# A change to a kernel

A Trainium2 kernel in raw Bass for eight cores. Each change is traced through the code before it is run; then its result is given, and at the end why.

## The inputs

From the reference program:

~~~python
kernel_name = 'mk_sandwich_d1_jaxref_r8_0d72cb'
_drawn_inputs = setup_inputs
def setup_inputs(seed: int=0):
    np.random.seed(seed)
    _w = jnp.asarray
    def _L0_attn_setup():
        import jax, jax.numpy as jnp
        import numpy as np
        HEADS = 16
        DIM_HEAD = 64
        key = jax.random.key(seed)
        ks = jax.random.split(key, 5)
        b, n, dim = (4, 256, 128)
        return {'x': jax.random.normal(ks[0], (b, n, dim), dtype=jnp.float32), 'Wq': jax.random.normal(ks[1], (dim, HEADS * DIM_HEAD), dtype=jnp.float32) * dim ** (-0.5), 'Wkv': jax.random.normal(ks[2], (dim, DIM_HEAD), dtype=jnp.float32) * dim ** (-0.5), 'null_kv': jax.random.normal(ks[3], (DIM_HEAD,), dtype=jnp.float32), 'Wout': jax.random.normal(ks[4], (HEADS * DIM_HEAD, dim), dtype=jnp.float32) * (HEADS * DIM_HEAD) ** (-0.5)}
    _L0_attn_in = _L0_attn_setup()
    def _L0_ffn_setup():
        import jax, jax.numpy as jnp
        import numpy as np
        DIM = 128
        HIDDEN = 512
        E = 8
        K = 2
        def _ffn_hidden(h, multiple_of=32):
            h = int(2 * h / 3)
            return multiple_of * ((h + multiple_of - 1) // multiple_of)
        EXP_HID = _ffn_hidden(HIDDEN)
        SH_HID = _ffn_hidden(HIDDEN // 2)
        def _swiglu(t, a, b, c):
            return jax.nn.silu(t @ a) * (t @ c) @ b
        key = jax.random.key(seed)
        ks = jax.random.split(key, 8)
        def xavier(k, shape, fan_in, fan_out):
            lim = np.sqrt(6.0 / (fan_in + fan_out)).astype(np.float32)
            return jax.random.uniform(k, shape, jnp.float32, -lim, lim)
        return {'x': jax.random.normal(ks[0], (2, 256, DIM), jnp.float32), 'gate_w': xavier(ks[1], (E, DIM), DIM, E), 'w1': xavier(ks[2], (E, DIM, EXP_HID), DIM, EXP_HID), 'w2': xavier(ks[3], (E, EXP_HID, DIM), EXP_HID, DIM), 'w3': xavier(ks[4], (E, DIM, EXP_HID), DIM, EXP_HID), 'sw1': xavier(ks[5], (DIM, SH_HID), DIM, SH_HID), 'sw2': xavier(ks[6], (SH_HID, DIM), SH_HID, DIM), 'sw3': xavier(ks[7], (DIM, SH_HID), DIM, SH_HID)}
    _L0_ffn_in = _L0_ffn_setup()
    _d = {'L0_attn_x': _L0_attn_in['x'], 'L0_attn_Wq': _L0_attn_in['Wq'], 'L0_attn_Wkv': _L0_attn_in['Wkv'], 'L0_attn_null_kv': _L0_attn_in['null_kv'], 'L0_attn_Wout': _L0_attn_in['Wout'], 'L0_ffn_gate_w': _L0_ffn_in['gate_w'], 'L0_ffn_w1': _L0_ffn_in['w1'], 'L0_ffn_w2': _L0_ffn_in['w2'], 'L0_ffn_w3': _L0_ffn_in['w3'], 'L0_ffn_sw1': _L0_ffn_in['sw1'], 'L0_ffn_sw2': _L0_ffn_in['sw2'], 'L0_ffn_sw3': _L0_ffn_in['sw3']}
    _x0 = _d['L0_attn_x']
    _d['L0_attn_x'] = jax.random.normal(jax.random.fold_in(jax.random.key(seed), 1), (2, 1024, 128), dtype=_x0.dtype)
    del _x0
    return _d
def setup_inputs(seed=0):
    import zlib
    import numpy as np
    out = dict(_drawn_inputs(seed))
    spreads = {}
    factors = {}
    for name, (base, spread) in spreads.items():
        noise = np.random.default_rng([zlib.crc32(name.encode()), seed]).standard_normal(out[name].shape)
        drawn = base * np.exp(spread * noise) if base else spread * noise
        out[name] = jnp.asarray(drawn.astype(out[name].dtype))
    for name, factor in factors.items():
        out[name] = (out[name] * factor).astype(out[name].dtype)
    return out
~~~

## The kernel

This version passes the check below. Parts that the changes do not touch are left out, as marked.

~~~python
from contextlib import ExitStack
import numpy as np
import concourse.bass as bass
from concourse import mybir
F32 = mybir.dt.float32
F32R = mybir.dt.float32r
BF16 = mybir.dt.bfloat16
ALU = mybir.AluOpType
ACT = mybir.ActivationFunctionType
AX_X = mybir.AxisListType.X
CORES = 8
P = 128
CH = 512
EPS = 1e-5
MASKED = -1.0e38
LOWEST = -3.0e38
def pieces_of_hidden(experts, hid, shared_hid):
    shared = [(c, min(P, shared_hid - c), None) for c in range(0, shared_hid, P)]
    pieces = shared[:1]
    owners = []
    for c in range(0, experts * hid, P):
        owner = (c // hid, (c + P - 1) // hid)
        if owner[0] != owner[1] or owner not in owners:
            owners.append(owner)
        pieces.append((shared_hid + c, P, len(owners) - 1))
    return pieces + shared[1:]
def wide_parts(p, dh, experts, tiles, heads, group):
    def spans(sizes):
        ends = np.cumsum(sizes)
        return [(int(e) - n, int(e)) for e, n in zip(ends, sizes)]
    return spans([p, 2 * dh, experts, 1, tiles]), spans([p, heads * group, 3 * p + 2, heads * tiles])
def gate_patterns(experts, hid):
    patterns = []
    for c in range(0, experts * hid, P):
        owner = (c + np.arange(P)) // hid
        if owner[0] != owner[-1] or not patterns or patterns[-1][-1] != owner[0] or patterns[-1][0] != owner[0]:
            patterns.append(owner)
    return patterns
def sandwich_layer(nc, x_own, x_keys, wq, wide_f, wide_b, wout, w_up, sw2, w2, select, out):
    TOK, D = x_own.shape
    N = x_keys.shape[0]
    DH = 64
    HEADS = wq.shape[1] // DH
    QH = 4
    QUADS = HEADS // QH
    PAIRS = HEADS // 2
    KB = N // P
    STRIDE = N // TOK
    TB = TOK // P
    GQ = P // QH
    E = select.shape[0] - DH
    UNITS_UP = w_up.shape[2]
    SHID = sw2.shape[0]
    HID = w2.shape[0] // E
    K_SCALE = float(DH) ** -0.5
    assert D == P and DH == 64 and N == 2 * CH and TB == 2 and GQ * KB == TOK and KB == 8
    PIECES = pieces_of_hidden(E, HID, SHID)
    NPC = len(PIECES)
    SHARED = [i for i, (_, _, gate) in enumerate(PIECES) if gate is None]
    gated = {i: n for n, i in enumerate(i for i in range(NPC) if i not in SHARED)}
    GATES = select.shape[1]
    COLS = QH * TOK
    HALF = COLS // 2
    ORDER = [[0], [1, 7], [2, 6], [3, 5], [4]]
    BLOCKED = [[(0, 0), (1, 0), (3, 0)], [(2, 0)], [(0, 1), (1, 1)], [(2, 1), (3, 1)], [(4, 1), (6, 1)],
# ... lines 66 to 75 left out
    S, NPB, QB = len(steps), 3, 3
    start.append(S)
    LQ = start[QUADS - 1]
    WEIGH_AT = [(0,), (), (1, 2), (), (3, 4)]
    BLOCK_STEPS = 2
    def total(parts):
        return sum(QH * (t1 - t0) for _, t0, t1 in parts)
    def others(s):
        return [part for part in steps[s][1] if part[0]]
    def first_tile_of(s):
        q, end = steps[s][0], steps[s][1][0][2]
        return next(i for i in range(start[q], start[q + 1]) if steps[i][1][0][0] == 0 and steps[i][1][0][2] == end)
    def edge_groups(s):
        q = steps[s][0]
        if s == start[q + 1] - 1:
            return (KB // 2, KB) if q == QUADS - 1 else (0, KB)
        return (0, KB // 2) if s == LQ + BLOCK_STEPS - 1 else None
# ... lines 93 to 111 left out
    U = len(units)
    SLOTS = 1 + max(u[3] for u in units)
    MB = 3
    FIRST_FILL = {1: ["max"] * 3, 2: ["max"] * 5, 3: ["max"] * 5 + ["q"], 4: ["max"] * 1, 5: ["mt"]}
    WARM = (24, 3, 3, 8)
    FILL = {0: ["max"] * 4, 1: ["max"] * 4 + ["q"], 2: ["max"] * 5, 3: ["max", "den", "mt"], 4: []}
# ... lines 118 to 121 left out
        for pos, kinds in (FILL if q else FIRST_FILL).items():
# ... lines 123 to 135 left out
    HALF_UNITS, TURN_AT = sum(u[0] < KB // 2 for u in units), 7
# ... lines 137 to 139 left out
        for pos, made in sorted(fill_of(q).items()):
# ... lines 141 to 143 left out
    KEYS_AT_A_TIME = ((0, KB // 4), (KB // 4, KB // 2), (KB // 2, KB))
    NORM_ENGINE = ["dve", "dve", "act", "dve"] * 2
    NORM_NO = [NORM_ENGINE[:t + 1].count(engine) for t, engine in enumerate(NORM_ENGINE)]
    NCHUNK = 8
    CW = UNITS_UP // NCHUNK
    assert CW * NCHUNK == UNITS_UP
    with ExitStack() as ctx:
        def sb(name, shape, dt=F32):
            return ctx.enter_context(nc.sbuf_tensor(name, shape, dt))
        def sem(name):
            return ctx.enter_context(nc.semaphore(name))
# ... lines 155 to 172 left out
        q_split = sb("q_split", [P, QB, COLS], F32R)
        q_hi = sb("q_hi", [P, 2, COLS], F32R)
# ... lines 175 to 195 left out
        NRAW = 4
        wu_raw = sb("wu_raw", [P, NRAW, 2, CW])
        wu_hi, wu_lo = sb("wu_hi", [P, 2, UNITS_UP], F32R), sb("wu_lo", [P, 2, UNITS_UP], F32R)
        down_w = sb("down_w", [P, NPC, D])
# ... lines 200 to 202 left out
        BEHIND = min(NPC - 1, early_pieces.shape[1] - NPC)
        assert BEHIND + keys_pieces.shape[1] >= NPC and all(rows == P for _, rows, _ in PIECES[:-1])
        def down_low_part(i0, i1):
            return early_pieces[:, NPC + i0:NPC + i1, :] if i1 <= BEHIND else keys_pieces[:, i0 - BEHIND:i1 - BEHIND, :]
        NH, NHS = NPB * COLS // TOK, 2 * COLS // TOK
        hidden_hi, hidden_lo = [part[:, 0:2].rearrange("p q (c n) -> p (q c) n", n=TOK) for part in (q_hi, q_split)]
        down_sb = sb("down_sb", [P, TOK])
        silu_sb = xk_sb[:].rearrange("p t d -> p (t d)")[:, 0:3 * TOK].rearrange("p (i n) -> p i n", n=TOK)
        hidden = probs[:].rearrange("p s (c n) -> p (s c) n", n=TOK)
        result = sb("result", [P, TB, D])
        scores = ctx.enter_context(nc.psum_tensor("scores", [P, 2, 2, CH], F32))
        o_ps = ctx.enter_context(nc.psum_tensor("o_ps", [P, CH], F32))
        misc = ctx.enter_context(nc.psum_tensor("misc", [P, MB, CH], F32))
# ... lines 216 to 222 left out
        var_ready, sqrt_done, norm_done = sem("var_ready"), sem("sqrt_done"), sem("norm_done")
        rstd_ready, shift_ready, norm_act = sem("rstd_ready"), sem("shift_ready"), sem("norm_act")
        wout_centered, squared = sem("wout_centered"), sem("squared")
        x1_ready, x1_done = sem("x1_ready"), sem("x1_done")
        x_summed, mean_ready = sem("x_summed"), sem("mean_ready")
        eps_ready, tables_set = sem("eps_ready"), sem("tables_set")
        turned, t_high, t_low = sem("turned"), sem("t_high"), sem("t_low")
        consts_ready, weights_high, weights_low = sem("consts_ready"), sem("weights_high"), sem("weights_low")
        kv_filled, kv_high, kv_copied, kv_low = sem("kv_filled"), sem("kv_high"), sem("kv_copied"), sem("kv_low")
        v_turned, v_copied = sem("v_turned"), sem("v_copied")
        minus_ready, q_left = sem("minus_ready"), sem("q_left")
        q_filled, q_high, q_copied, q_low = sem("q_filled"), sem("q_high"), sem("q_copied"), sem("q_low")
        unit_filled, unit_max, m_ready = sem("unit_filled"), sem("unit_max"), sem("m_ready")
        mt_filled, rows_ready, rows_cleared = sem("mt_filled"), sem("rows_ready"), sem("rows_cleared")
        scores_ready, probs_ready, edge_ready = sem("scores_ready"), sem("probs_ready"), sem("edge_ready")
        av_done, o_copied, summed, sums_ready = sem("av_done"), sem("o_copied"), sem("summed"), sem("sums_ready")
        den_filled, den_turned, inv_small = sem("den_filled"), sem("den_turned"), sem("inv_small")
        inv_ready, o_done, proj_filled = sem("inv_ready"), sem("o_done"), sem("proj_filled")
        up_high, up_low = sem("up_high"), sem("up_low")
        logits_filled, logits_shifted, exp_done = sem("logits_filled"), sem("logits_shifted"), sem("exp_done")
        comb_ready, comb_turned, comb_high, comb_low = (sem("comb_ready"), sem("comb_turned"), sem("comb_high"),
                                                        sem("comb_low"))
        wide_filled, wide_copied = sem("wide_filled"), sem("wide_copied")
        down_high, down_low, hidden_high, hidden_low = (sem("down_high"), sem("down_low"), sem("hidden_high"),
                                                        sem("hidden_low"))
# ... lines 248 to 252 left out
        KV_BANKS, V_BANKS = (scores[:, 1, 1, :], o_ps[:]), (o_ps[:], scores[0:KB, 1, 1, 0:DH])
        O_LAST, DEN_LAST = [misc[:, use_no[kind, QUADS - 1, i] % MB, :] for kind, i in (("o", 1), ("den", 0))]
        O_BANKS = (o_ps[:], O_LAST)
        PROJ_BANKS = (misc[:, use_no["proj", QUADS - 1, 0] % MB, :], scores[:, 0, 0, :])
        TURN_BANKS = [scores[:, 1, t, 0:P] for t in range(TB)]
        LOGIT_BANK, WIDE_BANKS = DEN_LAST, (PROJ_BANKS[0], O_LAST)
        DOWN_BANK = o_ps[:, 0:TOK]
        END_BANKS = (DEN_LAST[:, 0:D], PROJ_BANKS[0][:, 0:D])
        def step_cols(s):
            return scores[:, s % 2, :, :].rearrange("p b n -> p (b n)")
        def query_bank(q):
            return misc[:, use_no["q", q, 0] % MB, :] if q else scores[:, 1, 0, :]
        def queries_of(part, q, odd):
            return part[:, q % QB, :].rearrange("p (g r a n) -> p r a g n", g=KB, r=2, n=GQ)[:, odd]
        def rounded_queries(q):
            return q_split if q else q_hi
        def pairs_of(bank):
            return bank.rearrange("p (a g n) -> p a g n", a=QH // 2, g=KB)
        def parity_of(part, odd):
            return part.rearrange("p (g r n) -> p g r n", r=2, n=GQ * QH // 2)[:, :, odd]
        def own_tokens(part):
            return part.rearrange("p (k n) -> p k n", k=KB)[:, :, 0:GQ]
        def up_bank(i):
            bank = O_LAST
            if i != UP_BANKS:
                n = i - (i > UP_BANKS)
                bank = scores[:, n // 2 % 2, n % 2, :]
            return bank.rearrange("p (m n) -> p m n", m=2)
        def chunk(c):
            return slice(c * CW, (c + 1) * CW)
        HIGH_AT = {1: (0, 1), 3: (2,), 4: (3,), 7: (4,), 9: (5,), 12: (6,), 14: (7,)}
        LOW_ON_POOL = {3: 2, 5: 3, 8: 4, 10: 5}
        LOW_FIRST = 2
        COPY_AT = 2
        UP_BANKS, WIDEN_AT = 4, 6
        FIRST_AT = (9, 10)
        LAG, SEL_AT = 10, 5
        SPLIT_LAG, SPLIT_END, CLOSING = 7, 3, 6
        split_at = {}
        for j in range(NPC):
            lag = SPLIT_LAG - max(0, min(SPLIT_LAG - SPLIT_END, (j - CLOSING) // 2))
            split_at.setdefault(min(j + lag, NPC), []).append(j)
        DOWN_CUT = [(0, BEHIND), (BEHIND, 2 * BEHIND), (2 * BEHIND, NPC - 1), (NPC - 1, NPC)]
        DOWN_AT = {LQ - 4: (0,), LQ - 2: (1,), LQ - 1: (2, 3)}
        QW = QH * DH
        def chunks_for(i):
            c0, rows, _ = PIECES[i]
            return (c0 + rows - 1) // CW + 1
        def tiles_of(engine, tiles=range(KB)):
            return [t for t in tiles if NORM_ENGINE[t] == engine]
        def add_up(eng, s):
            q = steps[s][0]
            eng.wait_ge(probs_ready, s + 1)
            eng.wait_ge(av_done, first_tile_of(s) + 1)
            off, n = 0, sums_after[s] - len(others(s))
            for kb, t0, t1 in others(s):
                w = QH * (t1 - t0)
                eng.wait_ge(summed, n) if n else None
                acc = psums[:, q % 2, QH * t0:QH * t1]
                eng.tensor_tensor(acc, acc, probs[:, step_no[s] % NPB, off:off + w], ALU.add).then_inc(summed, 1)
                off, n = off + w, n + 1
        @block.sync
        def _(sp):
            for loaded, (t0, t1) in zip(keys_loaded, KEYS_AT_A_TIME):
                sp.dma_start(xk_sb[:, t0:t1, :], x_keys[t0 * P:t1 * P, :].rearrange("(t p) d -> p t d", p=P)
                             ).then_inc(loaded, 16)
            sp.dma_start(wide_sb[:], wide_f).then_inc(wide_loaded, 16)
            sp.dma_start(wq_raw[:, 0:QW], wq[:, 0:QW]).then_inc(wq_loaded, 16)
            sp.dma_start(wideb_sb[:], wide_b).then_inc(masks_loaded, 16)
            sp.dma_start(wq_raw[:, QW:], wq[:, QW:]).then_inc(wq_rest_loaded, 16)
            for c in range(NCHUNK):
                if c == 1:
                    sp.dma_start(x_sb[:], x_own.rearrange("(t p) d -> p t d", p=P)).then_inc(own_loaded, 16)
                    sp.dma_start(wout_sb[:], wout.rearrange("(p k) n -> k p n", k=P)).then_inc(wout_loaded, 16)
                    sp.dma_start(sel_raw, select.rearrange("e g n -> e (g n)")).then_inc(sel_loaded, 16)
                if c == NRAW:
                    for i in SHARED:
                        c0, rows, _ = PIECES[i]
                        sp.dma_start(down_w[0:rows, i, :], sw2[c0:c0 + rows, :]).then_inc(down_loaded, 16)
                    sp.dma_start(down_w[:, min(gated):max(gated) + 1, :], w2.rearrange("(i p) d -> p i d", p=P)
                                 ).then_inc(down_loaded, 16)
                if c >= NRAW:
                    sp.wait_ge(up_low, c - NRAW + 1)
                sp.dma_start(wu_raw[:, c % NRAW, :, :], w_up[:, :, chunk(c)]).then_inc(up_loaded[c], 16)
            for t in range(TB):
                sp.wait_ge(result_ready, t + 1)
                sp.dma_start(out[t * P:(t + 1) * P, :], result[:, t, :]).then_inc(stored, 16)
            sp.wait_ge(stored, 16 * TB)
        DOWN_LOADS = 16 * (len(SHARED) + 1)
        @block.gpsimd
        def _(pool):
            pool.memset(key_scale[:], K_SCALE)
            pool.memset(eps_sb[:], EPS).then_inc(eps_ready, 1)
            pool.memset(m_all[:], 0.0)
            pool.memset(m_part[:], LOWEST).then_inc(consts_ready, 1)
            pool.memset(q_hi[:].bitcast(F32), 0.0).then_inc(rows_cleared, 1)
            def low(n, low_part, raw, high):
                pool.wait_ge(weights_high, n)
                pool.tensor_tensor(low_part, raw, high.bitcast(F32), ALU.subtract).then_inc(weights_low, 1)
            def low_experts(c):
                pool.wait_ge(up_high, c + 1)
                pool.tensor_tensor(wu_lo[:, :, chunk(c)], wu_raw[:, c % NRAW, :, :],
                                   wu_hi[:, :, chunk(c)].bitcast(F32), ALU.subtract).then_inc(up_low, 1)
            pool.wait_ge(norm_done, len(tiles_of("dve")) // 2)
# ... lines 357 to 359 left out
            low(3, wq_lo[:, QW:], wq_raw[:, QW:], wq_hi[:, QW:])
            pool.wait_ge(q_high, 2)
            for half in (slice(0, HALF), slice(HALF, COLS)):
                pool.tensor_copy(q_split[0:DH, 0, half], q_hi[0:DH, 0, half].bitcast(F32)).then_inc(q_copied, 1)
            for h in range(2):
                pool.wait_ge(kv_high, 2 + h)
# ... lines 366 to 387 left out
            low_experts(NCHUNK - 1)
            pool.wait_ge(scores_ready, S)
            for n, (i0, i1) in enumerate(DOWN_CUT):
                rows = PIECES[i0][1]
# ... lines 392 to 407 left out
        def _(act):
            def deviations(n, first, tiles):
                act.wait_ge(var_ready, n)
                act.activation(std[:, first:first + tiles], mv[:, first:first + tiles, 1], ACT.Sqrt, bias=eps_sb[:]
                               ).then_inc(sqrt_done, 1)
            def sum_squares(n, src):
                act.activation(squares[:], src, ACT.Square, accum_out=square_sum[:, n:n + 1]).then_inc(squared, 1)
                act.wait_ge(squared, n + 1)
            def square_roots(n, end):
                act.activation(std[:, n:end], square_sum[:, n:end], ACT.Sqrt, bias=eps_sb[:], scale=1.0 / D
                               ).then_inc(sqrt_done, 1)
            def load_table(n, func):
                act.activation(scratch[:, n:n + 1], eps_sb[0:1, :], func).then_inc(tables_set, 1)
            def high_tokens(n, dst, bank):
                act.wait_ge(turned, n)
                act.activation(dst, bank, ACT.Copy).then_inc(t_high, 1)
            def high_queries(q):
                bank = pairs_of(query_bank(q))
                act.wait_ge(q_filled, q + 1)
                if q == 0:
                    act.wait_ge(rows_cleared, 1)
                for odd in range(2 if q else 1):
                    act.activation(queries_of(rounded_queries(q), q, odd)[0:DH], bank[odd * DH:(odd + 1) * DH], ACT.Copy
                                   ).then_inc(q_high, 1)
            def copy_queries(q):
                act.wait_ge(q_high, 2 * (q + 1))
                act.activation(q_hi[0:DH, q % 2, :], q_split[0:DH, q % QB, :].bitcast(F32), ACT.Copy
                               ).then_inc(q_copied, 1)
            def high_experts(c):
                act.wait_ge(up_loaded[c], 16)
                act.activation(wu_hi[:, :, chunk(c)], wu_raw[:, c % NRAW, :, :], ACT.Copy).then_inc(up_high, 1)
            def high_down(n):
                if n == 0:
                    act.wait_ge(down_loaded, DOWN_LOADS)
                    act.wait_ge(q_filled, QUADS)
                i0, i1 = DOWN_CUT[n]
                rows = PIECES[i0][1]
                act.activation(down_hi[0:rows, i0:i1, :], down_w[0:rows, i0:i1, :], ACT.Copy).then_inc(down_high, 1)
            def take_heads(q, src, dst):
                if q >= 2:
                    act.wait_ge(o_done, q - 1)
                act.activation(dst, src, ACT.Copy).then_inc(o_copied, 1)
            act.wait_ge(eps_ready, 1)
            load_table(0, ACT.Sqrt)
            def normalized(h):
                act.wait_ge(shift_ready, h + 1)
                for t in tiles_of("act", range(h * KB // 2, (h + 1) * KB // 2)):
                    act.activation(xn[:, t, :], xk_sb[:, t, :], ACT.Identity, bias=shift[:, t:t + 1],
                                   scale=rstd[:, t:t + 1]).then_inc(norm_act, 1)
            deviations(1, 0, KB // 2)
            act.wait_ge(wide_loaded, 16)
            act.activation(wkv_hi[:], wkv_raw, ACT.Copy).then_inc(weights_high, 1)
            act.activation(minus_ident[0:DH, DH:2 * DH], ident[0:DH, 0:DH], ACT.Copy, scale=-1.0).then_inc(minus_ready, 1)
            normalized(0)
            deviations(2, KB // 2, KB // 2)
            act.wait_ge(wq_loaded, 16)
            act.activation(wq_hi[:, 0:QW], wq_raw[:, 0:QW], ACT.Copy).then_inc(weights_high, 1)
            normalized(1)
            high_tokens(1, xk_hi[:, 0:CH], scores[:, 0, 0, :])
            act.activation(kf[:, 0:1], null_col[0:DH, :], ACT.Copy, scale=K_SCALE).then_inc(kv_copied, 1)
            act.activation(k_hi[:, 0:1], null_col, ACT.Copy, scale=K_SCALE).then_inc(kv_high, 1)
            high_tokens(2, xk_hi[:, CH:], scores[:, 0, 1, :])
            act.wait_ge(wq_rest_loaded, 16)
            act.activation(wq_hi[:, QW:], wq_raw[:, QW:], ACT.Copy).then_inc(weights_high, 1)
            def high_keys(h):
                act.wait_ge(kv_filled, h + 1)
                act.activation(k_hi[:, 1 + h * CH:1 + (h + 1) * CH], KV_BANKS[h], ACT.Copy, scale=K_SCALE
                               ).then_inc(kv_high, 1)
            high_keys(0)
            high_queries(0)
            high_keys(1)
            for h in range(2):
                act.activation(kf[:, 1 + h * CH:1 + (h + 1) * CH], KV_BANKS[h][0:DH], ACT.Copy, scale=K_SCALE
                               ).then_inc(kv_copied, 1)
            act.wait_ge(q_left, 1)
            for odd in range(2):
                act.activation(queries_of(q_split, 0, odd)[DH:P],
                               pairs_of(query_bank(0))[odd * DH:(odd + 1) * DH], ACT.Copy
                               ).then_inc(q_low, 1)
            load_table(1, ACT.Exp)
            act.wait_ge(v_turned, 1)
            act.activation(v_sb[:], V_BANKS[0].rearrange("p (k d) -> p k d", d=DH), ACT.Copy).then_inc(v_copied, 1)
            act.activation(v_edge[:], V_BANKS[1], ACT.Copy).then_inc(v_copied, 1)
            act.activation(gate_hi[:], gate_raw, ACT.Copy).then_inc(weights_high, 1)
            for s, (q, parts) in enumerate(steps):
                pos, first = place[s], 0
                act.wait_ge(scores_ready, s + 1)
                if parts[0][0] == 0:
                    _, t0, t1 = parts[0]
                    if q >= 2 and t0 == 0:
                        act.wait_ge(den_filled, q - 1)
                    first = QH * (t1 - t0)
# ... lines 500 to 508 left out
                if edge_groups(s):
                    e0, e1 = (QH * g for g in edge_groups(s))
                    act.activation(probs_edge[:, q % 2, e0:e1],
                                   step_cols(s)[0:KB, total(parts):total(parts) + e1 - e0], ACT.Exp
                                   ).then_inc(edge_ready, 1)
                if pos == 0 and q:
                    act.wait_ge(av_done, s)
                    take_heads(q - 1, o_ps[:], o_sb[:, (q - 1) % 2, :])
                for kind, of, _ in fill_of(q).get(pos - 1, []):
                    if kind == "q":
                        high_queries(of)
                if s == SEL_AT:
                    act.wait_ge(sel_loaded, 16)
                    act.activation(sel[:].rearrange("e g n -> e (g n)"), sel_raw, ACT.Copy).then_inc(sel_ready, 1)
                if pos == COPY_AT and q < QUADS - 1:
                    copy_queries(q + 1)
                for c in HIGH_AT.get(s, ()):
                    high_experts(c)
                for n in DOWN_AT.get(s, ()):
                    high_down(n)
                if s == BLOCK_STEPS - 1:
                    high_queries(1)
            load_table(2, ACT.Sqrt)
            act.wait_ge(x_summed, 1)
            act.activation(x_mean[:], x_sum[:], ACT.Copy, scale=1.0 / D).then_inc(mean_ready, 1)
            for t in range(TB):
                act.wait_ge(proj_filled, t + 1)
                sum_squares(2 * t, PROJ_BANKS[t][:, 0:D])
# ... lines 537 to 546 left out
            def silu(i):
                rows = PIECES[i][1]
                act.wait_ge(up_filled, i + 1)
                if i >= 3:
                    act.wait_ge(hidden_ready, i - 2)
                act.activation(silu_sb[0:rows, i % 3, :], up_bank(i)[0:rows, 0, :], ACT.Silu).then_inc(silu_done, 1)
            def high_hidden(i):
                rows, gate = PIECES[i][1:]
                if gate is None:
                    act.wait_ge(hidden_ready, i + 1)
                else:
                    act.wait_ge(scaled, gated[i] + 1)
                if i >= NHS:
                    act.wait_ge(down_done, i - NHS + 1)
                act.activation(hidden_hi[0:rows, i % NHS, :], hidden[0:rows, i % NH, :], ACT.Copy
                               ).then_inc(hidden_high, 1)
            for i in range(NPC + 1):
                if i < NPC:
                    silu(i)
                if i == UP_BANKS - 1:
                    act.wait_ge(comb_turned, 1)
                    act.activation(comb_t[0:E, :], WIDE_BANKS[0][0:E, 0:TOK], ACT.Copy).then_inc(comb_high, 1)
                if WIDEN_AT <= i + 1 < WIDEN_AT + GATES // 2:
                    k = i + 1 - WIDEN_AT
                    act.wait_ge(wide_filled, k + 1)
                    act.activation(comb_wide[:, 2 * k:2 * k + 2, :],
                                   WIDE_BANKS[k % 2].rearrange("p (g n) -> p g n", g=2), ACT.Copy
                                   ).then_inc(wide_copied, 1)
                for j in split_at.get(i, ()):
# ... lines 576 to 578 left out
            for t in range(TB):
                tokens = slice(t * P, (t + 1) * P)
                act.activation(down_sb[:, tokens], DOWN_BANK[:, tokens], ACT.Copy).then_inc(down_copied, 1)
            for t in range(TB):
                act.wait_ge(end_turned, t + 1)
# ... lines 584 to 586 left out
        def _(pe):
# ... lines 588 to 600 left out
            def queries(q):
                bank = take(("q", q, 0)) if q else query_bank(0)
                for weights, tokens in ((wq_hi, xk_hi), (wq_lo, xk_hi), (wq_hi, xk_lo)):
                    if q == 0:
                        pe.wait_ge(t_high if tokens is xk_hi else t_low, 2)
                    for j in range(2):
                        mm = pe.matmul(bank[:, j * TOK:(j + 1) * TOK], weights[:, (2 * q + j) * P:(2 * q + j + 1) * P],
                                       own_tokens(tokens), start=j == 0 and weights is wq_hi and tokens is xk_hi,
                                       stop=tokens is xk_lo, skip_group_check=True)
                mm.then_inc(q_filled, 1)
            def maximum_unit(q, i):
                g, c0, n, _, _ = units[i]
                queries_now = q_split[:, q % QB, :] if q else q_hi[:, 0, :]
                if i == 0:
                    pe.wait_ge(q_low if q else q_high, 2 * (q + 1))
                if q == 0:
                    pe.wait_ge(kv_high, 2 if c0 + n <= CH else 3)
                bank = take(("max", q, i))
                mm = pe.matmul(bank[:, 0:n], queries_now[:, g * P:(g + 1) * P], k_hi[:, c0:c0 + n], start=True,
                               stop=True)
                mm.then_inc(unit_filled, 1)
            def turn_maxima(q, half=1):
                pe.wait_ge(m_ready, q + half + 1)
                bank = take(("mt", q, half))
                pe.matmul(bank[DH:DH + KB, 0:P], m_all[:], ident, start=True, stop=True).then_inc(mt_filled, 1)
            def denominators(q):
                pe.wait_ge(sums_ready, q + 1)
                bank = take(("den", q, 0))
                for odd in range(2):
                    mm = pe.matmul(bank[odd * DH:(odd + 1) * DH, :], key_scale[:], parity_of(psums[:, q % 2, :], odd),
                                   start=True, stop=True, skip_group_check=True)
                mm.then_inc(den_filled, 1)
            def score(s):
                q, parts = steps[s]
                par, pos = q % 2, place[s]
                if pos == 0:
                    pe.wait_ge(q_low, 2 * (q + 1))
                if q == 0 and pos in (0, BLOCK_STEPS):
                    pe.wait_ge(q_copied, 1 if pos == 0 else 2)
                if s >= 2:
                    pe.wait_ge(probs_ready, s - 1)
# ... lines 642 to 650 left out
                def high(kb, dst, cols, masked, first):
                    pe.matmul(dst, k_hi[:, kb * P:(kb + 1) * P], q_split[:, q % QB, cols], start=first, stop=False,
                              skip_group_check=True)
                def low(kb, dst, cols, masked, first):
                    return pe.matmul(dst, k_lo[:, kb * P:(kb + 1) * P], q_hi[:, par, cols], start=False, stop=True,
                                     skip_group_check=True)
                second = any(t1 > P for _, _, t1 in parts)
                if pos == 0 or s in (BLOCK_STEPS, LQ + BLOCK_STEPS):
                    for part in made:
                        high(*part)
                    if q == 0:
                        pe.wait_ge(kv_low, 1 if pos == 0 else 2)
                    else:
                        pe.wait_ge(q_copied, q + 2)
                    for part in made:
                        pe.wait_ge(rows_ready, 2 * q + (2 if part[2].stop > COLS // 2 else 1))
                        mm = low(*part)
                else:
                    if pos == 1:
                        pe.wait_ge(rows_ready, 2 * q + (2 if second else 1))
                    for part in made:
                        high(*part)
                        mm = low(*part)
                for _, dst, _, masked, _ in made:
                    if masked:
                        mm = pe.matmul(dst[:, 0:P], identb, maskt, start=False, stop=True, skip_group_check=True)
                if edge_groups(s):
                    e0, e1 = (QH * g for g in edge_groups(s))
                    dst, last = step_cols(s)[0:KB, at:at + e1 - e0], slice(GQ * e0 + GQ - 1, GQ * e1, GQ)
                    pe.matmul(dst, k_hi[:, P:N + 1:P], q_split[:, q % QB, last], start=True, stop=False)
                    pe.matmul(dst, k_lo[:, P:N + 1:P], q_hi[:, par, last], start=False, stop=True)
                    mm = pe.matmul(dst, identb[0:KB, 0:KB], maske[0:KB, e0:e1], start=False, stop=True,
                                   skip_group_check=True)
                mm.then_inc(scores_ready, 1)
            def edge_of(q, g0, g1, odd):
                return probs_edge[:, q % 2, QH * g0:QH * g1].rearrange("p (g r a) -> p g r a", r=2, a=QH // 2)[:, :, odd]
            def weigh(s):
                q, parts = steps[s]
                pe.wait_ge(probs_ready, s + 1)
                if place[s] == 0 and q:
                    pe.wait_ge(o_copied, q)
                bank = o_ps[:]
# ... lines 693 to 695 left out
                for kb, t0, t1 in parts:
                    w, dst = QH * (t1 - t0), slice(QH // 2 * t0, QH // 2 * t1)
                    src = probs[:, step_no[s] % NPB, off:off + w] if kb else psums[:, q % 2, QH * t0:QH * t1]
                    for odd in range(2):
                        mm = pe.matmul(bank[odd * DH:(odd + 1) * DH, dst], v_sb[:, kb, :], parity_of(src, odd),
                                       start=kb == 0 and (t0 == 0 or q == QUADS - 1), stop=False, skip_group_check=True)
                    off += w if kb else 0
                if edge_groups(s):
# ... lines 704 to 709 left out
            def denominators_of_edge(g0, g1):
                for odd in range(2):
                    mm = pe.matmul(DEN_LAST[odd * DH:(odd + 1) * DH, P // 2 * g0 + GQ - 1:P // 2 * g1:GQ],
                                   key_scale[0:KB, :], edge_of(QUADS - 1, g0, g1, odd), start=False, stop=True,
                                   skip_group_check=True)
                return mm
            def denominators_of_block(t):
                q, half = QUADS - 1, slice(t * HALF // 2, (t + 1) * HALF // 2)
                pe.wait_ge(summed, sums_after[LQ + BLOCK_STEPS - 1 if t == 0 else S - 1])
                if t == 0:
                    take(("den", q, 0))
                else:
                    pe.wait_ge(den_turned, QUADS)
                for odd in range(2):
                    mm = pe.matmul(DEN_LAST[odd * DH:(odd + 1) * DH, half], key_scale[:],
                                   parity_of(psums[:, q % 2, t * HALF:(t + 1) * HALF], odd), start=True, stop=False,
                                   skip_group_check=True)
                return denominators_of_edge(0, KB // 2) if t == 0 else mm
            def denominators_of_last_step():
                q, off = QUADS - 1, 0
                for kb, t0, t1 in others(S - 1):
                    w = QH * (t1 - t0)
                    for odd in range(2):
                        pe.matmul(DEN_LAST[odd * DH:(odd + 1) * DH, QH // 2 * t0:QH // 2 * t1], key_scale[:],
                                  parity_of(probs[:, step_no[S - 1] % NPB, off:off + w], odd), start=False, stop=True,
                                  skip_group_check=True)
                    off += w
                return denominators_of_edge(KB // 2, KB)
            def project(t, pairs, done=False):
                for p in pairs:
                    mm = pe.matmul(PROJ_BANKS[t][:, 0:D], heads_out[:, p, t * P:(t + 1) * P], wout_sb[:, p, :],
                                   start=p == 0, stop=p == PAIRS - 1)
                if done:
                    mm.then_inc(proj_filled, 1)
            def keep_warm(n, bank):
                some = key_scale[:].bitcast(BF16)
                for _ in range(n):
                    pe.matmul(bank.rearrange("p (j n) -> p j n", j=CH // P), some,
                              some.unsqueeze(1).broadcast_to([P, CH // P, P]), start=True, stop=True,
                              skip_group_check=True)
# ... lines 750 to 757 left out
            def keys_of(h, weights, tokens, first=False, last=False):
                return pe.matmul(KV_BANKS[h], weights[:], tokens[:, h * CH:(h + 1) * CH], start=first, stop=last)
# ... lines 760 to 799 left out
            weigh(1)
            def make(q, pos, part):
                for kind, of, i in fill_of(q).get(pos, [])[part]:
                    if kind == "q":
                        queries(of)
                    elif kind == "max":
                        maximum_unit(of, i)
                    elif kind == "mt":
                        turn_maxima(of)
                    else:
                        denominators(of)
            for s, (q, _) in enumerate(steps):
# ... lines 812 to 823 left out
                if s == LQ + BLOCK_STEPS:
                    denominators_of_block(0).then_inc(den_filled, 1)
                    take(("proj", QUADS - 1, 0))
                    pe.wait_ge(wout_centered, 1)
                    pe.wait_ge(o_done, QUADS - 1)
                    project(0, range(PAIRS - 2))
            denominators_of_block(1)
# ... lines 831 to 833 left out
            weigh(S - 1)
            pe.wait_ge(o_done, QUADS)
            project(0, range(PAIRS - 2, PAIRS), done=True)
            project(1, range(PAIRS - 2))
            pe.wait_ge(o_done, QUADS + 1)
            project(1, range(PAIRS - 2, PAIRS), done=True)
            def logits_of(t, parts):
                for tokens, gate in parts:
                    mm = pe.matmul(LOGIT_BANK[:, t * E:(t + 1) * E], tokens[:, t * P:(t + 1) * P], gate[:],
                                   start=t == 0 and tokens is xo_hi and gate is gate_hi, stop=tokens is xo_lo,
                                   skip_group_check=True)
                return mm
            def turn_tokens(t):
                pe.wait_ge(norm_done, len(tiles_of("dve")) + t + 1)
                pe.transpose(TURN_BANKS[t], xn[:, t, :], ident).then_inc(turned, 1)
# ... lines 849 to 851 left out
            pe.wait_ge(weights_low, 4)
            pe.wait_ge(den_turned, QUADS + 1)
            pe.wait_ge(t_high, 3)
            logits_of(0, ((xo_hi, gate_hi), (xo_hi, gate_lo)))
# ... lines 856 to 877 left out
            def down(i):
                rows = PIECES[i][1]
                parts = ((down_hi[:, i, :], hidden_hi, hidden_high),
                         (down_low_part(i, i + 1)[:, 0, :], hidden_hi, hidden_high),
                         (down_hi[:, i, :], hidden_lo, hidden_low))
                for n, (weights, units_part, ready) in enumerate(parts):
                    pe.wait_ge(ready, i + 1)
                    mm = pe.matmul(DOWN_BANK, weights[0:rows], units_part[0:rows, i % NHS, :],
                                   start=i == 0 and n == 0, stop=i == NPC - 1 and n == len(parts) - 1)
                mm.then_inc(down_done, 1)
            def spread_gate():
                pe.wait_ge(comb_ready, 1)
                for t in range(TB):
                    mm = pe.transpose(WIDE_BANKS[0][0:E, t * P:(t + 1) * P], comb[:, t, :], ident)
                mm.then_inc(comb_turned, 1)
            def widen(k):
                pe.wait_ge(comb_low, 1)
                pe.wait_ge(sel_ready, 1)
                if k >= 2:
                    pe.wait_ge(wide_copied, k - 1)
                elif k == 1:
                    pe.wait_ge(hidden_ready, UP_BANKS + 1)
                for j in range(2):
                    mm = pe.matmul(WIDE_BANKS[k % 2][:, j * TOK:(j + 1) * TOK], sel[:, 2 * k + j, :], comb_t[:],
                                   start=True, stop=True)
                mm.then_inc(wide_filled, 1)
# ... lines 904 to 920 left out
        def _(dve):
            links = [0]
            def link(ins):
                links[0] += 1
                ins.then_inc(vec, 1)
                dve.wait_ge(vec, links[0])
            def aggregate(first, tiles):
                for t in range(first, first + tiles):
                    done = dve.bn_aggr(mv[:, t, :], stats[:, t, :])
                done.then_inc(var_ready, 1)
            def low_tokens(n, dst, bank, high):
                dve.wait_ge(t_high, n)
                dve.tensor_tensor(dst, bank, high.bitcast(F32), ALU.subtract).then_inc(t_low, 1)
            def low_queries(q):
                bank = pairs_of(query_bank(q))
                for odd in range(2):
                    part = queries_of(q_split, q, odd)
                    dve.wait_ge(q_high, 2 * q + odd + 1)
                    dve.tensor_tensor(part[DH:P], bank[odd * DH:(odd + 1) * DH], part[0:DH].bitcast(F32),
                                      ALU.subtract).then_inc(q_low, 1)
            def maxima(q, i):
                g, _, n, slot, masked = units[i]
                dve.wait_ge(unit_filled, U * q + i + 1)
                if i == 0 and q:
                    dve.wait_ge(m_ready, q + 1)
                part, bank = m_part[:, g, slot:slot + 1], misc[:, use_no["max", q, i] % MB, 0:n]
                if masked:
                    dve.tensor_tensor_reduce(out=bank, in0=bank, in1=maskn[:, 3 * P + 2 - n:], scale=1.0,
                                             scalar=LOWEST, op0=ALU.add, op1=ALU.max, accum_out=part
                                             ).then_inc(unit_max, 1)
                else:
                    dve.tensor_reduce(part, bank, AX_X, ALU.max).then_inc(unit_max, 1)
            def whole_maxima(q, groups=slice(0, KB), n=U):
                dve.wait_ge(unit_max, U * q + n)
                if q or groups.start:
                    dve.wait_ge(mt_filled, q + 1 if q else 1)
                dve.tensor_reduce(m_all[:, groups], m_part[:, groups, :], AX_X, ALU.max).then_inc(m_ready, 1)
            def spread_rows(q, half):
                turned_max = misc[DH:DH + KB, use_no["mt", q, half if q == 0 else 1] % MB, 0:P]
                dve.wait_ge(mt_filled, half + 1 if q == 0 else q + 2)
                if q >= 2:
                    dve.wait_ge(scores_ready, start[q - 1])
                if q < 2 and half == 0:
                    dve.wait_ge(rows_cleared, 1)
                rows = q_hi[DH:DH + KB, q % 2, :].rearrange("p (g n) -> p g n", g=KB)
                groups = slice(half * KB // 2, (half + 1) * KB // 2)
                dve.tensor_tensor(rows[:, groups, :], turned_max.unsqueeze(1).broadcast_to([KB, KB // 2, P]),
                                  delta_sb[DH:DH + KB, groups].unsqueeze(2).broadcast_to([KB, KB // 2, P]), ALU.mult
                                  ).then_inc(rows_ready, 1)
            def normalize(n, bank, cols, pairs, tokens, source, copied):
# ... lines 971 to 982 left out
                else:
                    dve.wait_ge(av_done, LQ + BLOCK_STEPS if n == QUADS - 1 else S)
                if n == 0:
                    dve.wait_ge(sel_ready, 1)
# ... lines 987 to 989 left out
            def normalize_quad(q):
                normalize(q, misc[:, use_no["den", q, 0] % MB, :], slice(0, HALF), slice(2 * q, 2 * q + 2),
                          slice(0, TOK), o_sb[:, q % 2, :], True)
            def normalize_block(t):
                half = slice(t * HALF // 2, (t + 1) * HALF // 2)
                normalize(QUADS - 1 + t, DEN_LAST, half, slice(PAIRS - 2, PAIRS), slice(t * P, (t + 1) * P),
                          O_BANKS[t][:, half], False)
            def without_mean(dst, src, total, rows):
                return dve.scalar_tensor_tensor(out=dst, in0=total.broadcast_to([P, rows, D]), scalar=-1.0 / D, in1=src,
                                                op0=ALU.mult, op1=ALU.add)
# ... lines 1000 to 1007 left out
            def statistics(part):
                dve.wait_ge(keys_loaded[part], 16)
                for t in range(*KEYS_AT_A_TIME[part]):
                    done = dve.bn_stats(stats[:, t, :], xk_sb[:, t, :])
                return done
            def scales(h):
                half = slice(h * HK, (h + 1) * HK)
                dve.wait_ge(sqrt_done, h + 1)
                dve.reciprocal(rstd[:, half], std[:, half]).then_inc(rstd_ready, 1)
                dve.wait_ge(rstd_ready, h + 1)
                dve.scalar_tensor_tensor(out=shift[:, half], in0=mv[:, half, 0], scalar=-1.0, in1=rstd[:, half],
                                         op0=ALU.mult, op1=ALU.mult).then_inc(shift_ready, 1)
            HK = KB // 2
# ... lines 1021 to 1038 left out
            dve.tensor_copy(queries_of(q_hi, 0, 1)[0:DH],
                            pairs_of(query_bank(0))[DH:P]).then_inc(q_high, 1)
            dve.wait_ge(consts_ready, 2)
            for i in range(U):
# ... lines 1043 to 1073 left out
            def reciprocals(n, done, end):
                dve.wait_ge(sqrt_done, done)
                link(dve.reciprocal(rstd[:, n:end], std[:, n:end]))
            def norm_of_heads(t):
                n = 2 * t
                reciprocals(n, 3 + n, n + 1)
                dve.scalar_tensor_tensor(out=x1_rest[:, t, :], in0=PROJ_BANKS[t][:, 0:D], scalar=rstd[:, n:n + 1],
                                         in1=x_rest[:, t, :], op0=ALU.mult, op1=ALU.add).then_inc(x1_ready, 1)
            def norm_of_residual(t):
                n = 2 * t + 1
                reciprocals(n, 3 + n, n + 1)
                dve.tensor_scalar(xn[:, t, :], x1_rest[:, t, :], rstd[:, n:n + 1], None, ALU.mult
                                  ).then_inc(norm_done, 1)
# ... lines 1087 to 1119 left out
            def product(i):
                rows = PIECES[i][1]
                dve.wait_ge(silu_done, i + 1)
                if i >= NH:
                    dve.wait_ge(hidden_low, i - NH + 1)
                dve.tensor_tensor(hidden[0:rows, i % NH, :], silu_sb[0:rows, i % 3, :], up_bank(i)[0:rows, 1, :],
                                  ALU.mult).then_inc(hidden_ready, 1)
            def low_hidden(i):
                rows = PIECES[i][1]
                dve.wait_ge(hidden_high, i + 1)
                dve.tensor_tensor(hidden_lo[0:rows, i % NHS, :], hidden[0:rows, i % NH, :],
                                  hidden_hi[0:rows, i % NHS, :].bitcast(F32), ALU.subtract).then_inc(hidden_low, 1)
# ... lines 1132 to 1146 left out
def kernel(L0_attn_x, L0_attn_Wq, L0_attn_Wkv, L0_attn_null_kv, L0_attn_Wout, L0_ffn_gate_w, L0_ffn_w1, L0_ffn_w2,
# ... lines 1148 to 1153 left out
    B, N, D = x.shape
    per = CORES // B
    E, _, HID = L0_ffn_w1.shape
    QH, KB = 4, N // P
    GQ = P // QH
    def side_by_side(shared, w):
        return np.concatenate([np.asarray(shared), np.asarray(w).transpose(1, 0, 2).reshape(D, E * HID)], axis=1)
    patterns = gate_patterns(E, HID)
    DH = np.asarray(L0_attn_null_kv).shape[0]
# ... lines 1163 to 1175 left out
    def wide(spans, parts, dtype):
        a = np.zeros((P, spans[-1][1]), dtype)
        for (c0, c1), (r0, part) in zip(spans, parts):
            a[r0:r0 + part.shape[0], c0:c1] = part
        return a
# ... lines 1181 to 1185 left out
    for core in range(CORES):
# ... lines 1187 to 1190 left out
        query = per * np.tile(np.arange(GQ), QH) + c
# ... lines 1192 to 1200 left out
    args = [nc.dram_tensor(name, a.shape, mybir.dt.from_np(a.dtype), kind="ExternalInput").ap()
            for name, a in in_maps[0].items()]
    args.append(nc.dram_tensor("out", (N // per, D), F32, kind="ExternalOutput").ap())
# ... lines 1204 to 1211 left out
~~~

## The check

Each version is built for the chip and then run in the instruction-level simulator with its race detector on. The run must end, and the outputs must be finite and agree with the reference within bounds. A version can fail by a data race, a semaphore race, a deadlock, NaN or inf, wrong values, a read of memory that it has not written, or a refusal by the build. The simulator fills memory that was never written with NaN and refuses most reads of bytes that still belong to an earlier tile.

## Change 1, to the kernel above

~~~diff
--- before.py
+++ after.py
@@ -232,6 +232,7 @@
         v_turned, v_copied = sem("v_turned"), sem("v_copied")
         minus_ready, q_left = sem("minus_ready"), sem("q_left")
         q_filled, q_high, q_copied, q_low = sem("q_filled"), sem("q_high"), sem("q_copied"), sem("q_low")
+        q_moved = sem("q_moved")
         unit_filled, unit_max, m_ready = sem("unit_filled"), sem("unit_max"), sem("m_ready")
         mt_filled, rows_ready, rows_cleared = sem("mt_filled"), sem("rows_ready"), sem("rows_cleared")
         scores_ready, probs_ready, edge_ready = sem("scores_ready"), sem("probs_ready"), sem("edge_ready")
@@ -283,7 +284,6 @@
         HIGH_AT = {1: (0, 1), 3: (2,), 4: (3,), 7: (4,), 9: (5,), 12: (6,), 14: (7,)}
         LOW_ON_POOL = {3: 2, 5: 3, 8: 4, 10: 5}
         LOW_FIRST = 2
-        COPY_AT = 2
         UP_BANKS, WIDEN_AT = 4, 6
         FIRST_AT = (9, 10)
         LAG, SEL_AT = 10, 5
@@ -313,6 +313,12 @@
                 off, n = off + w, n + 1
         @block.sync
         def _(sp):
+            def move_queries(q):
+                sp.wait_ge(q_high, 2 * (q + 1))
+                if q >= 2:
+                    sp.wait_ge(scores_ready, start[q - 1])
+                sp.dma_start(q_hi[0:DH, q % 2, :].bitcast(F32), q_split[0:DH, q % QB, :].bitcast(F32)
+                             ).then_inc(q_moved, 16)
             for loaded, (t0, t1) in zip(keys_loaded, KEYS_AT_A_TIME):
                 sp.dma_start(xk_sb[:, t0:t1, :], x_keys[t0 * P:t1 * P, :].rearrange("(t p) d -> p t d", p=P)
                              ).then_inc(loaded, 16)
@@ -331,9 +337,13 @@
                         sp.dma_start(down_w[0:rows, i, :], sw2[c0:c0 + rows, :]).then_inc(down_loaded, 16)
                     sp.dma_start(down_w[:, min(gated):max(gated) + 1, :], w2.rearrange("(i p) d -> p i d", p=P)
                                  ).then_inc(down_loaded, 16)
+                if c == NRAW + 2:
+                    move_queries(1)
                 if c >= NRAW:
                     sp.wait_ge(up_low, c - NRAW + 1)
                 sp.dma_start(wu_raw[:, c % NRAW, :, :], w_up[:, :, chunk(c)]).then_inc(up_loaded[c], 16)
+            for q in range(2, QUADS):
+                move_queries(q)
             for t in range(TB):
                 sp.wait_ge(result_ready, t + 1)
                 sp.dma_start(out[t * P:(t + 1) * P, :], result[:, t, :]).then_inc(stored, 16)
@@ -429,10 +439,6 @@
                 for odd in range(2 if q else 1):
                     act.activation(queries_of(rounded_queries(q), q, odd)[0:DH], bank[odd * DH:(odd + 1) * DH], ACT.Copy
                                    ).then_inc(q_high, 1)
-            def copy_queries(q):
-                act.wait_ge(q_high, 2 * (q + 1))
-                act.activation(q_hi[0:DH, q % 2, :], q_split[0:DH, q % QB, :].bitcast(F32), ACT.Copy
-                               ).then_inc(q_copied, 1)
             def high_experts(c):
                 act.wait_ge(up_loaded[c], 16)
                 act.activation(wu_hi[:, :, chunk(c)], wu_raw[:, c % NRAW, :, :], ACT.Copy).then_inc(up_high, 1)
@@ -520,8 +526,6 @@
                 if s == SEL_AT:
                     act.wait_ge(sel_loaded, 16)
                     act.activation(sel[:].rearrange("e g n -> e (g n)"), sel_raw, ACT.Copy).then_inc(sel_ready, 1)
-                if pos == COPY_AT and q < QUADS - 1:
-                    copy_queries(q + 1)
                 for c in HIGH_AT.get(s, ()):
                     high_experts(c)
                 for n in DOWN_AT.get(s, ()):
@@ -661,7 +665,7 @@
                     if q == 0:
                         pe.wait_ge(kv_low, 1 if pos == 0 else 2)
                     else:
-                        pe.wait_ge(q_copied, q + 2)
+                        pe.wait_ge(q_moved, 16 * q)
                     for part in made:
                         pe.wait_ge(rows_ready, 2 * q + (2 if part[2].stop > COLS // 2 else 1))
                         mm = low(*part)
~~~

### Trace

1. The diff, hunk by hunk.
 - A semaphore `q_moved` is added. One name serves every move.
 - `COPY_AT` is dropped.
 - On SP, `move_queries(q)` is added: it waits on `q_high` and, from q = 2, on `scores_ready`. It then copies `q_split[0:DH, q % QB, :]` to `q_hi[0:DH, q % 2, :]` by DMA and adds 16 to `q_moved`.
 - SP calls it for q = 1 before chunk 6 of `wu_raw`, and for q = 2, 3 after chunk 7.
 - On ACT, `copy_queries` and its call at position 2 go, and with them the increments of `q_copied` for q = 1..3.
 - On PE, the first step of a later quad waits for `q_moved >= 16 * q` instead of `q_copied >= q + 2`.

2. Is the new operand legal? Both sides are SBUF and both are bitcast to F32, so there is no cast, and SP may issue a plain copy. The shape is 64 partitions by `COLS` = 4 * 256 = 1024 words, with dim 0 as the partition. 64 partitions divide into k = 16 engines. The bytes are already rounded values, which ACT wrote into the F32R tensor, and the copy keeps the bits. No objection here.

3. Who writes the source before each move? `high_queries(q)` makes two `q_high` increments per later quad. Quad 0 gives one on ACT and one on DVE (`dve.tensor_copy(queries_of(q_hi, 0, 1)...)`). The totals are 2, 4, 6, 8 and the waits are 4, 6, 8 for q = 1, 2, 3. The upper half of `q_split`, from `low_queries`, lies on partitions 64..127, which the DMA does not touch. The source is complete.

4. Are destination bytes free? For q = 1, slot 1 held only the Pool memset in these rows. ACT waits `rows_cleared` in `high_queries(0)` before its `q_high` increments, so SP's wait carries that order. For q = 2, slot 0 was read by quad 0, and the wait is `scores_ready >= start[1]`. For q = 3, slot 1 was read by quad 1, and the wait is `scores_ready >= start[2]`. The increment sits on the last matmul of each step, edge matmuls included, and the Trainium skill's TensorE page has matmuls finishing in program order. The quad 0 maxima also read slot 0; most of their scheduling is not printed, but `m_ready` feeds `rows_ready`, which the quad 0 scores need. The write-after-read is closed.

5. Can the SP queue stall in a ring? Its order is chunk 4 (`up_low >= 1`), chunk 5 (`up_low >= 2`), move 1 (`q_high >= 4`), chunk 6 (`up_low >= 3`), chunk 7 (`up_low >= 4`), move 2, move 3. `q_high` 4 comes from `high_queries(1)` at s = 1, after `HIGH_AT[1]` has rounded chunks 0 and 1, which were loaded earlier. `up_low` 4 needs chunk 3, rounded at s = 4, with Pool's subtraction keyed at 5. Chunk 6 is wanted only at s = 12 and chunk 7 at s = 14. Move 2 waits for quad 0, which needs no `q_moved`; move 3 waits for quad 1, which needs only move 1. No ring is visible in the printed lines. Parts of Pool's loop are left out.

6. Who else used `q_copied`? Quad 0 still waits for 1 and 2, and Pool still makes both in its two `tensor_copy` halves. The printed waits on this semaphore are satisfied.

7. What may `q_moved >= 16` mean at quad 1? One semaphore counts all three moves. By the time PE waits for 16, can move 2 already be adding to it? Move 2 is gated by `q_high >= 6` and `scores_ready >= start[1]`. The second is met when the last score step of quad 0 completes. PE's wait for `q_moved >= 16` comes later, in `score(start[1])`, after that step's `high` matmuls. The gate therefore does not place move 2 behind PE's wait.

8. Does another line put move 2 behind the completion of move 1? SP never waits on `q_moved`. Between the two come chunk 6 and chunk 7 with `up_low` waits, and those concern Pool and ACT work on expert weights. `high_queries(2)` depends on `q_filled`, not on any move. Issue on the same SP queue gives no help: the Trainium skill's DMA page says completion is not FIFO per issuing engine, and that two DMAs in flight on one semaphore let early engine increments of the later fill the count of the earlier. So 16 can be made up of, say, 15 engines of move 1 and one of move 2.

9. The last trip, numerically: move 3 is gated by `q_high >= 8` and `scores_ready >= start[2]`. The latter shows that PE passed the wait for 16 in quad 1. It says nothing of the wait for 32, which PE meets inside `score(start[2])`, after the increment that releases move 3. Nothing between moves 2 and 3 on SP is anything but these two waits. If SP reaches move 2 late, both can go out almost back to back. The value 32 can then mix move 2's and move 3's increments. For q = 3 the wait is 48, the full total, and is sound.

10. How do the existing shared DMA semaphores compare? `down_loaded` is waited for only at `DOWN_LOADS`, the sum of all its loads, and `stored` only at `16 * TB`. The weight chunks have `up_loaded[c]` each, and the key parts have their own entries in `keys_loaded`. Those forms leave no partial count to confuse. `q_moved` alone is waited for at 16 and 32 while a later DMA may be adding. The question of step 7 stays open and becomes the finding.

11. Remaining places: `q_hi` and `q_split` become `hidden_hi` and `hidden_lo` in the feed-forward part. Those writes follow the last quad's scores, and PE has by then waited for 48, so all moves have landed. The removed ACT waits on `q_high` leave no printed reader uncovered.

12. Weighing: the partial waits on `q_moved` are unordered with the next move's increments, at 16 and again at 32. This holds in the ordering of the program, even if the actual timing lets each move finish early. Wrong bytes would need a move to be slow by nearly a quad, so values should stay right in a run; the detector should object to the semaphore itself. A data race on `q_hi` is the consequence and ranks second. The chance to pass lies in the detector treating moves on one SP queue as ordered. Forecast: a semaphore race.

Verdict before the run: it fails with a semaphore race (chance of passing: 20 in 100).

### Result

The version failed with a semaphore race.

~~~text
SemaphoreRace: SP (I-81) increments semaphore 153:q_moved from 16 to 32 and is not ordered after PE (I-918)'s wait for it >= 16, which can be met by SP (I-74) (incremented it to 16) and also by this update: on hardware the wait may pass after either.
~~~

## Trying a fix

Steps 7 and 8 found this. I-74 is move 1, I-81 move 2, and I-918 PE's quad 1 wait for 16. Step 9's wait for 32 has the same slip with move 3. Ordering each move after the previous move's counted increments cures both.

~~~diff
--- before.py
+++ after.py
@@ -318,4 +318,5 @@
                 if q >= 2:
                     sp.wait_ge(scores_ready, start[q - 1])
+                    sp.wait_ge(q_moved, 16 * (q - 1))
                 sp.dma_start(q_hi[0:DH, q % 2, :].bitcast(F32), q_split[0:DH, q % QB, :].bitcast(F32)
                              ).then_inc(q_moved, 16)
~~~

SP now waits for 16 before move 2 and for 32 before move 3, so every later increment is ordered after those counted by PE's wait. Each awaited move is already issued and depends on no later one, so no ring is added. No semaphore or memory is added. The remaining risk is a second fault behind the first, such as an ordering in left-out lines that rested on ACT's removed `q_copied` increments; the printed readers show none. Chance of passing: 88 in 100.

The patched version passed the check.

The pass confirms that ordering each move behind the previous one's counted increments satisfies the detector; the patched version was not run on a chip. The patch cures both partial waits, 16 and 32, with one line. It gives up having two moves in flight: SP holds move 3 until move 2 has landed. The change's DMA copies all stay. No other printed place needs mending.

## Why change 1 failed

The rule that decides the case: an increment that a wait did not count is safe if it is ordered after the wait, or after the increments that the wait counted. The message shows that the second move had neither order. The patch supplies the second one.

Before the change, ACT made the later copies itself, one increment each. They ran in order on one engine, so a later copy could not fill in for an earlier one.

A chip is exposed too: the Trainium skill's DMA page says early engine completions of a later DMA can fill an earlier one's count, so PE could read stale `q_hi`. That harm was not run.

The trace in hindsight. The forecast was right. Steps 7 and 8 decided it: the gate `scores_ready >= start[1]` does not follow PE's wait for 16, and no SP wait on `q_moved` closes the gap. Recounted, the totals behind the `q_high` waits of 4, 6, 8 and the `q_moved` waits of 16, 32, 48 are right; what failed is the order of the increments, not the numbers. Steps 4 and 5 rest partly on left-out scheduling lines, for the quad 0 maxima and for Pool's loop, and say so. Steps 7 and 8 have a gap that they do not name: they never place `high_queries(2)`, which meets `q_high >= 6`, against PE's wait for 16, and only the message settles that. The patched version keeps the same moves and gates and adds one SP wait, so the doubts about the reuse of `q_hi` and a ring on SP are settled as far as the check goes. Step 9's second ambiguity, at 32, is in the code but was not reported; the added wait removes it as well.

To carry over. When several DMAs that may be in flight together count on one semaphore, check for each partial wait that the next DMA is issued only after that wait has passed, or after the increments that it counts have all arrived; an issue order on one queue provides neither.
